# A change to a kernel

A Trainium2 kernel in Tile for eight cores. Each change is traced through the code before it is run; then its result is given, and at the end why.

## The inputs

From the reference program:

~~~python
kernel_name = 'mk_xattn_ffn_d1_seqx_r8_5b2e82'
~~~

The reference program's inputs, by name, type and shape, before any split over the cores:

~~~text
x: bfloat16 [16, 128, 128]
ctx_1024: bfloat16 [16, 128, 128]
L0_xattn_Wq: bfloat16 [128, 128]
L0_xattn_bq: bfloat16 [128]
L0_xattn_Wk: bfloat16 [128, 128]
L0_xattn_bk: bfloat16 [128]
L0_xattn_Wv: bfloat16 [128, 128]
L0_xattn_bv: bfloat16 [128]
L0_xattn_Wo: bfloat16 [128, 128]
L0_xattn_bo: bfloat16 [128]
L0_ffn_w1: bfloat16 [4, 128, 512]
L0_ffn_b1: bfloat16 [4, 512]
L0_ffn_w2: bfloat16 [4, 512, 128]
L0_ffn_b2: bfloat16 [4, 128]
L0_ffn_wr: bfloat16 [128, 4]
L0_ffn_br: bfloat16 [4]
~~~

## The kernel

This version passes the check below.

~~~python
import numpy as np
import concourse.bass as bass
import concourse.tile as tile
from concourse import mybir
BF = mybir.dt.bfloat16
F32 = mybir.dt.float32
ALU = mybir.AluOpType
ACT = mybir.ActivationFunctionType
AX = mybir.AxisListType
ET = mybir.EngineType
R8 = float(1.0 / np.sqrt(8.0))
EPS = 1e-5
CSH = 0.25
def input_shard_spec():
    sh = (("core_a", "core_b", "hbm"), None, None)
    return {"x": sh, "ctx_1024": sh}
def _bc(ap, axis, n):
    a = ap.unsqueeze(axis)
    shape = list(a.shape)
    shape[axis] = n
    return a.broadcast_to(shape)
def kernel(tc, ins, outs):
    nc = tc.nc
    out = outs[0]
    g = lambda n: ins[n]
    with (
        tc.sbuf_pool(name="sb", bufs=1) as sb,
        tc.psum_pool(name="ps", bufs=2) as ps,
    ):
        with tc.manual_schedule(engines={ET.Activation, ET.DVE, ET.PE, ET.SP, ET.Pool}):
            o_sb = body(tc, nc, g, sb, ps)
        every = [sb.tile([128, 8, 128], BF, name=f"every{b}") for b in range(2)]
        with tc.collective(replica_groups=[list(range(8))], shared_outs=[e[:] for e in every], sems=2) as cc:
            incs = [cc.remote_dma_broadcast_einops(every[b][:], o_sb[b][:], remote_sem=cc.sems[b], repeat="R p f -> S p R f") for b in range(2)]
            for b in range(2):
                cc.wait_inc(cc.sems[b], incs[b], acquire=[every[b][:]])
        for b in range(2):
            nc.sync.dma_start(out=out[:, :, :].rearrange("(r b) s d -> b s r d", b=2)[b], in_=every[b][:])
def body(tc, nc, g, sb, ps):
    V, S, PE, GP = nc.vector, nc.scalar, nc.tensor, nc.gpsimd
    def T(shape, name, dt=BF):
        return sb.tile(shape, dt, name=name)
    def P(tag, name, dt=F32):
        return ps.tile([128, 512 if dt == F32 else 1024], dt, name=name, tag=tag)
    def mm(o, l, r, start=False, stop=True):
        PE.matmul(o, l, r, start=start, stop=stop, skip_group_check=True)
    x_sb, c_sb = T([128, 2, 128], "x_sb"), T([128, 2, 128], "c_sb")
    wq, wk, wv, wo = (T([128, 128], n) for n in ("wq", "wk", "wv", "wo"))
    w1, w2 = T([128, 4, 512], "w1"), T([128, 16, 128], "w2")
    wr = T([128, 4], "wr")
    bqk = T([128, 2], "bqk")
    b1p, b2p, rowp = T([128, 512], "b1p"), T([128, 128], "b2p"), T([128, 264], "rowp")
    bvp, bop, brp = rowp[:, 0:128], rowp[:, 128:256], rowp[:, 256:260]
    D = nc.sync.dma_start
    D(out=wq[:], in_=g("L0_xattn_Wq")[:, :])
    S.dma_start(out=c_sb[:], in_=g("ctx_1024")[:, :, :].rearrange("b s d -> s b d"))
    D(out=x_sb[:], in_=g("x")[:, :, :].rearrange("b s d -> s b d"))
    S.dma_start(out=wk[:], in_=g("L0_xattn_Wk")[:, :])
    D(out=bqk[:, 1:2], in_=g("L0_xattn_bk")[:].unsqueeze(1))
    D(out=bqk[:, 0:1], in_=g("L0_xattn_bq")[:].unsqueeze(1))
    S.preload_act_table_set("natural_log_exp_and_others")
    sh = T([128, 160], "sh")
    ident = sh[:, 15:143]
    blk = T([128, 16], "blk")
    msk = T([128, 16, 16], "msk")
    kte, kto = T([128, 2, 144], "kte"), T([128, 2, 144], "kto")
    row0 = T([128, 128], "row0")
    ee = T([128, 4, 128], "ee")
    gbp = T([128, 16, 128], "gbp")
    nmk = T([128, 4, 4, 4], "nmk")
    one, on4, cen = T([128, 128], "one"), T([128, 128], "on4"), T([128, 128], "cen")
    lg = T([128, 2, 8], "lg", F32)
    mhalf, eps, ve = T([128, 1], "mhalf", F32), T([128, 1], "eps", F32), T([128, 2], "ve", F32)
    zz = T([128, 128], "zz")
    V.memset(zz[:], 0.0)
    V.memset(sh[:], 0.0)
    V.memset(blk[:], 1.0)
    V.memset(msk[:], 0.0)
    V.memset(ee[:], 0.0)
    V.memset(eps[:], EPS)
    V.memset(kte[:], 0.0)
    V.memset(kto[:], 0.0)
    V.memset(rowp[:], 0.0)
    V.memset(row0[:], 0.0)
    V.memset(row0[0:1, :], 1.0)
    V.memset(b1p[:], 0.0)
    GP.affine_select(out=sh[:], in_=sh[:], pattern=[[-1, 160]], compare_op=ALU.not_equal, fill=1.0, base=15, channel_multiplier=1)
    GP.affine_select(out=blk[:], in_=blk[:], pattern=[[-8, 16]], compare_op=ALU.is_ge, fill=0.0, base=0, channel_multiplier=1)
    GP.affine_select(out=blk[:], in_=blk[:], pattern=[[8, 16]], compare_op=ALU.is_ge, fill=0.0, base=7, channel_multiplier=-1)
    GP.affine_select(out=msk[:], in_=msk[:], pattern=[[-1, 16], [0, 16]], compare_op=ALU.is_ge, fill=-1.0e30, base=0, channel_multiplier=1)
    GP.affine_select(out=ee[:], in_=ee[:], pattern=[[-1, 4], [0, 128]], compare_op=ALU.not_equal, fill=1.0 / (128 * CSH), base=0, channel_multiplier=1)
    GP.tensor_scalar(out=cen[:], in0=ident, scalar1=-1.0 / 128, scalar2=None, op0=ALU.add)
    blkq = T([128, 16], "blkq")
    GP.tensor_scalar(out=blkq[:], in0=blk[:], scalar1=bqk[:, 0:1], scalar2=R8, op0=ALU.mult, op1=ALU.mult)
    GP.memset(mhalf[:], -0.5)
    GP.memset(on4[:], -CSH)
    GP.memset(one[:], 1.0)
    GP.memset(lg[:], -1.0e30)
    GP.memset(b2p[:], 0.0)
    GP.memset(nmk[:], 1.0)
    D(out=w1[:], in_=g("L0_ffn_w1")[:, :, :].rearrange("e d h -> d e h"))
    D(out=wv[:], in_=g("L0_xattn_Wv")[:, :])
    D(out=bvp[0:1, :], in_=g("L0_xattn_bv")[:].unsqueeze(0))
    D(out=b1p[0:4, :], in_=g("L0_ffn_b1")[:, :])
    D(out=wo[:], in_=g("L0_xattn_Wo")[:, :])
    D(out=bop[0:1, :], in_=g("L0_xattn_bo")[:].unsqueeze(0))
    D(out=w2[:], in_=g("L0_ffn_w2")[:, :, :].rearrange("e (j h) d -> h (e j) d", j=4))
    D(out=wr[:], in_=g("L0_ffn_wr")[:, :])
    D(out=brp[0:1, :], in_=g("L0_ffn_br")[:].unsqueeze(0))
    D(out=b2p[0:4, :], in_=g("L0_ffn_b2")[:, :])
    ws = T([128, 1], "ws", F32)
    wqc = T([128, 128], "wqc")
    V.tensor_reduce(out=ws[:], in_=wq[:], axis=AX.X, op=ALU.add)
    V.scalar_tensor_tensor(out=wqc[:], in0=ws[:].broadcast_to([128, 128]), scalar=-1.0 / 128, in1=wq[:], op0=ALU.mult, op1=ALU.add)
    cT, xT = T([128, 2, 128], "cT"), T([128, 2, 128], "xT")
    wkT, wvT, wqT, woT = (T([128, 128], n) for n in ("wkT", "wvT", "wqT", "woT"))
    st1 = T([128, 2, 6], "st1", F32)
    mv1 = T([128, 2, 2], "mv1", F32)
    ln1 = T([128, 2], "ln1", F32)
    std1, rst1 = T([128, 2], "std1", F32), T([128, 2], "rst1", F32)
    dmy = P("o", "dmy")
    def warm(n, t):
        for _ in range(n):
            mm(t[:, 384:512], zz[:], zz[:], start=True)
    warm(24, dmy)
    wq_p = P("tr", "wq_p", BF)
    PE.transpose(wq_p[:, 0:128], wqc[:], ident)
    S.copy(wqT[:], wq_p[:, 0:128])
    cT_p = P("tr", "cT_p", BF)
    for b in range(2):
        PE.transpose(cT_p[:, b * 128:(b + 1) * 128], c_sb[:, b, :], ident)
    V.tensor_copy(cT[:].rearrange("p b s -> p (b s)"), cT_p[:, 0:256])
    xT_p = P("o", "xT_p", BF)
    for b in range(2):
        PE.transpose(xT_p[:, b * 128:(b + 1) * 128], x_sb[:, b, :], ident)
    V.tensor_copy(xT[:].rearrange("p b s -> p (b s)"), xT_p[:, 0:256])
    wk_p = P("o", "wk_p", BF)
    PE.transpose(wk_p[:, 0:128], wk[:], ident)
    S.copy(wkT[:], wk_p[:, 0:128])
    q_p, k_p = [P("s", "q_p0"), P("s", "q_p1")], [P("h", "k_p0e"), P("h", "k_p0o"), P("o", "k_p1")]
    qT = T([128, 2, 128], "qT")
    warm(4, q_p[0])
    mm(q_p[0][:, 0:128], wqT[:], xT[:, 0, :], start=True)
    for i in range(2):
        mm(k_p[i][:, 0:128], wkT[:], cT[:, 0, :], start=True)
    mm(k_p[2][:, 0:128], wkT[:], cT[:, 1, :], start=True)
    mm(q_p[1][:, 0:128], wqT[:], xT[:, 1, :], start=True)
    for b in range(2):
        V.bn_stats(out=st1[:, b, :], in_=x_sb[:, b, :])
    for b in range(2):
        V.bn_aggr(out=mv1[:, b, :], in_=st1[:, b, :])
    V.tensor_scalar(out=kte[:, 0, 15:143], in0=k_p[0][:, 0:128], scalar1=bqk[:, 1:2], scalar2=None, op0=ALU.add)
    S.mul(qT[:, 0, :], q_p[0][:, 0:128], R8)
    S.activation(kto[:, 0, 14:142], k_p[1][:, 0:128], ACT.Identity, bias=bqk[:, 1:2])
    S.activation(ln1[:], mv1[:, :, 1], ACT.Ln, bias=eps[:])
    pr = [T([128, 16, 128], f"pr{b}") for b in range(2)]
    sc = [None, None]
    def qk_mul(b, r, u0, n):
        base = (kte, kto)[r][:, b, 2 * u0:2 * u0 + 128]
        src = bass.AP(tensor=base.tensor, offset=base.offset, ap=[base.ap[0], [2, n], [1, 128]])
        o = pr[b][:].rearrange("p (u r) s -> p r u s", r=2)[:, r, u0:u0 + n, :]
        V.tensor_tensor(out=o, in0=_bc(qT[:, b, :], 1, n), in1=src, op=ALU.mult)
    def qk_mm(b, r, u0, n):
        if sc[b] is None:
            sc[b] = P("s", f"sc{b}")
        for u in range(u0, u0 + n):
            w = 2 * u + r
            mm(sc[b][:, w * 16:w * 16 + 16], pr[b][:, w, :], blk[:], start=(w == 0), stop=False)
    dg = T([128, 2, 128], "dg")
    kb = T([128, 32], "kb")
    kbw = T([128, 2, 256], "kbw")
    v = T([128, 2, 128], "v")
    w1c = T([128, 4, 512], "w1c")
    def w1_mm(e):
        t = P("h", f"w1_p{e}")
        mm(t[:], cen[:], w1[:, e, :], start=True, stop=False)
        mm(t[:], ee[:, e, :], b1p[:])
        return t
    def w1_ev(e, t):
        S.copy(w1c[:, e, :], t[:])
    qk_mul(0, 0, 0, 8)
    qk_mul(0, 1, 0, 4)
    qk_mul(0, 1, 4, 4)
    kb_p, kbw_p = [None, None], [None, None]
    def kb_mm(b):
        kb_p[b] = P("tr", f"kb_p{b}")
        mm(kb_p[b][:, 0:16], kte[:, b, 15:143], blkq[:], start=True)
        S.copy(kb[:, b * 16:(b + 1) * 16], kb_p[b][:, 0:16])
    def kbw_seed(b):
        kbw_p[b] = P("h", f"kbw_p{b}")
        mm(kbw_p[b][:, 0:256], ident, msk[:].rearrange("p w c -> p (w c)"), start=True, stop=False)
    def kbw_mm(b):
        for w in range(16):
            mm(kbw_p[b][:, w * 16:(w + 1) * 16], sh[:, w:w + 128], kb[:, b * 16:(b + 1) * 16], stop=(w == 15))
    def kbw_ev(b):
        S.copy(kbw[:, b, :], kbw_p[b][:, 0:256])
    kb_mm(0)
    S.activation(std1[:], ln1[:], ACT.Exp, scale=0.5)
    for b in range(2):
        GP.tensor_scalar(out=dg[:, b, :], in0=ident, scalar1=std1[:, b:b + 1], scalar2=None, op0=ALU.mult)
    GP.affine_select(out=nmk[:], in_=nmk[:], pattern=[[1, 4], [0, 4], [-1, 4]], compare_op=ALU.not_equal, fill=0.0, base=0, channel_multiplier=0)
    GP.memset(gbp[:], 0.0)
    kbw_seed(0)
    kbw_seed(1)
    S.activation(kte[:, 1, 15:143], k_p[2][:, 0:128], ACT.Identity, bias=bqk[:, 1:2])
    kbw_mm(0)
    S.mul(qT[:, 1, :], q_p[1][:, 0:128], R8)
    kbw_ev(0)
    qk_mul(1, 0, 0, 8)
    qk_mm(0, 0, 0, 8)
    kb_mm(1)
    S.activation(kto[:, 1, 14:142], k_p[2][:, 0:128], ACT.Identity, bias=bqk[:, 1:2])
    qk_mm(0, 1, 0, 4)
    t0 = w1_mm(0)
    qk_mm(0, 1, 4, 4)
    mm(sc[0][:, 0:256], dg[:, 0, :], kbw[:, 0, :], stop=False)
    kbw_mm(1)
    kbw_ev(1)
    S.activation(rst1[:], ln1[:], ACT.Exp, scale=-0.5)
    wv_p = P("tr", "wv_p", BF)
    PE.transpose(wv_p[:, 0:128], wv[:], ident)
    S.copy(wvT[:].rearrange("p (d h) -> p h d", d=8), wv_p[:, 0:128].rearrange("p (h d) -> p h d", d=8))
    w1_ev(0, t0)
    nm = T([128, 2, 16], "nm")
    a = [T([128, 16, 16], f"a{b}") for b in range(2)]
    ash = [T([128, 16, 16], f"ash{b}") for b in range(2)]
    def maxes(b):
        V.tensor_reduce(out=nm[:, b, :], in_=sc[b][:, 0:256].rearrange("p (w h) -> p h w", w=16), axis=AX.X, op=ALU.max, negate=True)
        mm(sc[b][:, 0:256], ident, _bc(nm[:, b, :], 1, 16))
        S.activation(a[b][:].rearrange("p w h -> p (w h)"), sc[b][:, 0:256], ACT.Exp, scale=rst1[:, b:b + 1])
    def shifts(b):
        for h in range(2):
            ap_ = P("tr", f"ash_p{b}{h}")
            for w in range(8 * h, 8 * h + 8):
                c = (w - 8 * h) * 16
                mm(ap_[:, c:c + 16], sh[:, 30 - w:158 - w], a[b][:, w, :], start=(c == 0), stop=(c == 112))
            S.copy(ash[b][:, 8 * h:8 * h + 8, :].rearrange("p w h -> p (w h)"), ap_[:, 0:128])
    maxes(0)
    qk_mm(1, 0, 0, 8)
    qk_mul(1, 1, 0, 4)
    qk_mul(1, 1, 4, 4)
    t1 = w1_mm(1)
    v_p = P("tr", "v_p")
    for b in range(2):
        mm(v_p[:, b * 128:(b + 1) * 128], row0[:], bvp.rearrange("o (h d) -> o d h", d=8), start=True, stop=False)
        mm(v_p[:, b * 128:(b + 1) * 128], cT[:, b, :], wvT[:])
    S.copy(v[:].rearrange("p b c -> p (b c)"), v_p[:, 0:256])
    qk_mm(1, 1, 0, 4)
    shifts(0)
    qk_mm(1, 1, 4, 4)
    mm(sc[1][:, 0:256], dg[:, 1, :], kbw[:, 1, :], stop=False)
    w1_ev(1, t1)
    t2 = w1_mm(2)
    maxes(1)
    pv = [T([128, 16, 128], f"pv{b}") for b in range(2)]
    o_p = [None, None]
    def av(b, w0, n):
        if o_p[b] is None:
            o_p[b] = P("o", f"o_p{b}")
        V.tensor_tensor(
            out=pv[b][:, w0:w0 + n, :].rearrange("p w (d h) -> p w d h", h=16),
            in0=_bc(v[:, b, :].rearrange("p (d h) -> p d h", h=16), 1, n),
            in1=_bc(ash[b][:, w0:w0 + n, :], 2, 8), op=ALU.mult)
    def av_mm(b, w0, n):
        for w in range(w0, w0 + n):
            mm(o_p[b][:, 0:128], sh[:, w:w + 128], pv[b][:, w, :], start=(w == 0), stop=False)
    def sums(b):
        for w in range(16):
            mm(o_p[b][:, 128:144], ident, a[b][:, w, :], stop=(w == 15))
    rc = T([128, 2, 16], "rc", F32)
    on = T([128, 2, 128], "on")
    oT = T([128, 2, 128], "oT")
    x2_p = [None, None]
    st2, mv2, rst2 = T([128, 2, 6], "st2", F32), T([128, 2, 2], "mv2", F32), T([128, 2], "rst2", F32)
    x2 = T([128, 2, 128], "x2", F32)
    xn2, xT2 = T([128, 2, 128], "xn2"), T([128, 2, 128], "xT2")
    def norm(b):
        V.reciprocal(rc[:, b, :], o_p[b][:, 128:144])
        V.tensor_tensor(
            out=on[:, b, :].rearrange("p (h d) -> p d h", h=16),
            in0=o_p[b][:, 0:128].rearrange("p (d h) -> p d h", h=16),
            in1=_bc(rc[:, b, :], 1, 8), op=ALU.mult)
    def o_tr(b):
        t = P("tr", f"oT_p{b}", BF)
        PE.transpose(t[:, 0:128], on[:, b, :], ident)
        V.tensor_copy(oT[:, b, :], t[:, 0:128])
    def x2_seed(b):
        x2_p[b] = P("s", f"x2_p{b}")
        mm(x2_p[b][:, 0:128], ident, x_sb[:, b, :], start=True, stop=False)
        mm(x2_p[b][:, 0:128], row0[:], bop, stop=False)
    def ln2_stats(b):
        V.bn_stats(out=st2[:, b, :], in_=x2_p[b][:, 0:128])
        V.bn_aggr(out=mv2[:, b, :], in_=st2[:, b, :])
        V.tensor_scalar(out=ve[:, b:b + 1], in0=mv2[:, b, 1:2], scalar1=EPS, scalar2=None, op0=ALU.add)
        GP.tensor_tensor(out=rst2[:, b:b + 1], in0=ve[:, b:b + 1], in1=mhalf[:], op=ALU.pow)
    def ln2_norm(b):
        V.tensor_scalar(out=xn2[:, b, :], in0=x2_p[b][:, 0:128], scalar1=mv2[:, b, 0:1], scalar2=rst2[:, b:b + 1], op0=ALU.subtract, op1=ALU.mult)
    def ln2_tr(b):
        t = P("tr", f"xT2_p{b}", BF)
        PE.transpose(t[:, 0:128], xn2[:, b, :], ident)
        V.tensor_scalar(out=xT2[:, b, :], in0=t[:, 0:128], scalar1=CSH, scalar2=None, op0=ALU.add)
    gb = T([128, 4, 4], "gb")
    b1T = T([128, 4, 4], "b1T")
    rrow = T([128, 128], "rrow")
    top, hs = T([128, 2, 8], "top", F32), T([128, 2], "hs", F32)
    th, gt = T([128, 2, 4], "th", F32), T([128, 2, 4], "gt", F32)
    def router_mm(b):
        l_p = P("tr", f"l_p{b}")
        mm(l_p[:, 0:4], row0[:], brp, start=True, stop=False)
        mm(l_p[:, 0:4], on4[:], wr[:], stop=False)
        mm(l_p[:, 0:4], xT2[:, b, :], wr[:])
        return l_p
    def router(b, l_p):
        V.tensor_copy(lg[:, b, 0:4], l_p[:, 0:4])
        V.max(out=top[:, b, :], in_=lg[:, b, :])
        V.tensor_scalar(out=hs[:, b:b + 1], in0=top[:, b, 0:1], scalar1=top[:, b, 1:2], scalar2=-0.5, op0=ALU.add, op1=ALU.mult)
    def gates(b):
        S.activation(th[:, b, :], lg[:, b, 0:4], ACT.Tanh, bias=hs[:, b:b + 1])
        V.tensor_scalar(out=th[:, b, :], in0=th[:, b, :], scalar1=1.0, scalar2=0.5, op0=ALU.add, op1=ALU.mult)
        V.scalar_tensor_tensor(out=gt[:, b, :], in0=lg[:, b, 0:4], scalar=top[:, b, 1:2], in1=th[:, b, :], op0=ALU.is_ge, op1=ALU.mult)
    y_p, yv = [[], []], {}
    hT = [[T([128, 512], f"hT{b}{e}") for e in range(4)] for b in range(2)]
    acc = T([128, 2, 128], "acc", F32)
    o_sb = [T([128, 128], f"o_sb{b}") for b in range(2)]
    def hw1(b, e):
        h_p = P("h", f"h{b}{e}")
        for j in range(4):
            mm(h_p[:, j * 128:(j + 1) * 128], w1c[:, e, j * 128:(j + 1) * 128], xT2[:, b, :], start=(j == 0), stop=(j == 3))
        S.activation(hT[b][e][:], h_p[:], ACT.Gelu)
    def yw2(b, e, tag=None):
        if tag:
            y_p[b] += [(P(tag, f"y_p{b}{e}"), e)]
        t, e0 = y_p[b][-1]
        yv[b, e] = t[:, (e - e0) * 128:(e - e0 + 1) * 128]
        for j in range(4):
            mm(yv[b, e], hT[b][e][:, j * 128:(j + 1) * 128], w2[:, e * 4 + j, :], start=(e == e0 and j == 0), stop=False)
        mm(yv[b, e], ee[:, e, :], rrow[:], stop=True)
    def combine(b, e):
        V.scalar_tensor_tensor(
            out=o_sb[b][:] if e == 3 else acc[:, b, :], in0=yv[b, e], scalar=gt[:, b, e:e + 1],
            in1=x2[:, b, :] if e == 0 else acc[:, b, :], op0=ALU.mult, op1=ALU.add)
    av(0, 0, 8)
    av(0, 8, 8)
    av_mm(0, 0, 8)
    shifts(1)
    w1_ev(2, t2)
    av_mm(0, 8, 8)
    sums(0)
    x2_seed(0)
    av(1, 0, 8)
    norm(0)
    t3 = w1_mm(3)
    w1_ev(3, t3)
    av_mm(1, 0, 8)
    o_tr(0)
    wo_p = P("tr", "wo_p", BF)
    PE.transpose(wo_p[:, 0:128], wo[:], ident)
    S.copy(woT[:], wo_p[:, 0:128])
    b1T_p = P("tr", "b1T_p", BF)
    for j in range(4):
        PE.transpose(b1T_p[:, j * 128:(j + 1) * 128], b1p[:, j * 128:(j + 1) * 128], ident)
    S.copy(b1T[:], b1T_p[:, 0:512].rearrange("p (j e) -> p e j", j=4)[:, 0:4, :])
    S.preload_act_table(ACT.Gelu)
    S.activation(gb[:], b1T[:], ACT.Gelu)
    GP.tensor_tensor(out=gbp[:, :, 0:4], in0=_bc(gb[:].rearrange("p e j -> p (e j)"), 2, 4), in1=nmk[:].rearrange("p e j f -> p (e j) f"), op=ALU.mult)
    av(1, 8, 4)
    mm(x2_p[0][:, 0:128], oT[:, 0, :], woT[:])
    av_mm(1, 8, 4)
    av(1, 12, 4)
    ln2_stats(0)
    sums(1)
    x2_seed(1)
    av_mm(1, 12, 4)
    S.copy(x2[:, 0, :], x2_p[0][:, 0:128])
    norm(1)
    c_p = P("tr", "c_p")
    mm(c_p[:, 0:128], one[:], b2p[:], start=True, stop=False)
    for k in range(8):
        mm(c_p[:, 0:128], gbp[:, k, :], w2[:, k, :], stop=False)
    ln2_norm(0)
    o_tr(1)
    ln2_tr(0)
    mm(x2_p[1][:, 0:128], oT[:, 1, :], woT[:])
    hw1(0, 0)
    ln2_stats(1)
    S.copy(x2[:, 1, :], x2_p[1][:, 0:128])
    hw1(0, 1)
    l0 = router_mm(0)
    for k in range(8, 16):
        mm(c_p[:, 0:128], gbp[:, k, :], w2[:, k, :], stop=(k == 15))
    router(0, l0)
    ln2_norm(1)
    V.tensor_scalar(out=rrow[:], in0=c_p[:, 0:128], scalar1=128 * CSH, scalar2=None, op0=ALU.mult)
    hw1(0, 2)
    ln2_tr(1)
    gates(0)
    yw2(0, 0, "o")
    hw1(0, 3)
    yw2(0, 1)
    hw1(1, 0)
    yw2(0, 2, "s")
    l1 = router_mm(1)
    combine(0, 0)
    combine(0, 1)
    router(1, l1)
    hw1(1, 1)
    gates(1)
    yw2(0, 3)
    hw1(1, 2)
    combine(0, 2)
    combine(0, 3)
    yw2(1, 0, "o")
    yw2(1, 1)
    hw1(1, 3)
    yw2(1, 2, "s")
    combine(1, 0)
    combine(1, 1)
    yw2(1, 3, "tr")
    combine(1, 2)
    combine(1, 3)
    return o_sb
~~~

## The check

Each version is built for the chip and then run in the instruction-level simulator with its race detector on. The run must end, and the outputs must be finite and agree with the reference within bounds. A version can fail by a data race, a semaphore race, a deadlock, NaN or inf, wrong values, a read of memory that it has not written, or a refusal by the build. The simulator fills memory that was never written with NaN and refuses most reads of bytes that still belong to an earlier tile. Tile gives a tile its slot at its first write; tiles of one tag take their slots in the order in which the code first writes them, while other ready work may be reordered; a deadlock over slots is found when the kernel is built. The race detector takes semaphore waits and drains, with what follows from them, as order. Queue order serves between TensorE's matmuls and transposes, except in the row-tile case below; on another engine it does not order a compute instruction's write after an earlier compute instruction's read, whatever the distance. It also counts as data races, when nothing orders them, two engines on one PSUM bank and 32-partition quadrant, reads included; two matmuls from different row tiles of one tiling mode into one bank and quadrant; and two Pool instructions in which different Q7 cores both read or both write the same 16 partitions, the cores being counted from each operand's start partition. A wait on an engine's compute instruction covers its earlier compute instructions. Most reads of SBUF or PSUM bytes last written under another tensor's name are refused, padding included.

## Change 1, to the kernel above

~~~diff
--- before.py
+++ after.py
@@ -11,6 +11,15 @@
 R8 = float(1.0 / np.sqrt(8.0))
 EPS = 1e-5
 CSH = 0.25
+def _bf16_terms(x, n):
+    r = []
+    for _ in range(n):
+        b = np.float32(np.sqrt(max(x, 0.0)))
+        b = (b.view(np.uint32) & np.uint32(0xFFFF0000)).view(np.float32)
+        r.append(float(b))
+        x -= float(b) ** 2
+    return r
+EPS3 = _bf16_terms(128 * EPS, 3)
 def input_shard_spec():
     sh = (("core_a", "core_b", "hbm"), None, None)
     return {"x": sh, "ctx_1024": sh}
@@ -48,9 +57,10 @@
     wq, wk, wv, wo = (T([128, 128], n) for n in ("wq", "wk", "wv", "wo"))
     w1, w2 = T([128, 4, 512], "w1"), T([128, 16, 128], "w2")
     wr = T([128, 4], "wr")
-    bqk = T([128, 2], "bqk")
+    bqk, boc = T([128, 2], "bqk"), T([128, 1], "boc")
+    epr, bob = T([128, 4], "epr"), T([128, 128], "bob")
     b1p, b2p, rowp = T([128, 512], "b1p"), T([128, 128], "b2p"), T([128, 264], "rowp")
-    bvp, bop, brp = rowp[:, 0:128], rowp[:, 128:256], rowp[:, 256:260]
+    bvp, brp = rowp[:, 0:128], rowp[:, 128:132]
     D = nc.sync.dma_start
     D(out=wq[:], in_=g("L0_xattn_Wq")[:, :])
     S.dma_start(out=c_sb[:], in_=g("ctx_1024")[:, :, :].rearrange("b s d -> s b d"))
@@ -97,13 +107,17 @@
     GP.memset(one[:], 1.0)
     GP.memset(lg[:], -1.0e30)
     GP.memset(b2p[:], 0.0)
+    GP.memset(epr[:], 0.0)
+    for i, e in enumerate(EPS3):
+        GP.memset(epr[0:1, i:i + 1], e)
+    GP.tensor_scalar(out=bob[:], in0=one[:], scalar1=boc[:], scalar2=None, op0=ALU.mult)
     GP.memset(nmk[:], 1.0)
     D(out=w1[:], in_=g("L0_ffn_w1")[:, :, :].rearrange("e d h -> d e h"))
     D(out=wv[:], in_=g("L0_xattn_Wv")[:, :])
     D(out=bvp[0:1, :], in_=g("L0_xattn_bv")[:].unsqueeze(0))
     D(out=b1p[0:4, :], in_=g("L0_ffn_b1")[:, :])
     D(out=wo[:], in_=g("L0_xattn_Wo")[:, :])
-    D(out=bop[0:1, :], in_=g("L0_xattn_bo")[:].unsqueeze(0))
+    D(out=boc[:], in_=g("L0_xattn_bo")[:].unsqueeze(1))
     D(out=w2[:], in_=g("L0_ffn_w2")[:, :, :].rearrange("e (j h) d -> h (e j) d", j=4))
     D(out=wr[:], in_=g("L0_ffn_wr")[:, :])
     D(out=brp[0:1, :], in_=g("L0_ffn_br")[:].unsqueeze(0))
@@ -113,7 +127,8 @@
     V.tensor_reduce(out=ws[:], in_=wq[:], axis=AX.X, op=ALU.add)
     V.scalar_tensor_tensor(out=wqc[:], in0=ws[:].broadcast_to([128, 128]), scalar=-1.0 / 128, in1=wq[:], op0=ALU.mult, op1=ALU.add)
     cT, xT = T([128, 2, 128], "cT"), T([128, 2, 128], "xT")
-    wkT, wvT, wqT, woT = (T([128, 128], n) for n in ("wkT", "wvT", "wqT", "woT"))
+    wkT, wvT, wqT = (T([128, 128], n) for n in ("wkT", "wvT", "wqT"))
+    woT = T([128, 2, 128], "woT")
     st1 = T([128, 2, 6], "st1", F32)
     mv1 = T([128, 2, 2], "mv1", F32)
     ln1 = T([128, 2], "ln1", F32)
@@ -209,18 +224,16 @@
     qk_mul(1, 0, 0, 8)
     qk_mm(0, 0, 0, 8)
     kb_mm(1)
+    qk_mm(0, 1, 0, 4)
+    wv_p = P("o", "wv_p", BF)
+    PE.transpose(wv_p[:, 0:128], wv[:], ident)
+    S.copy(wvT[:].rearrange("p (d h) -> p h d", d=8), wv_p[:, 0:128].rearrange("p (h d) -> p h d", d=8))
     S.activation(kto[:, 1, 14:142], k_p[2][:, 0:128], ACT.Identity, bias=bqk[:, 1:2])
-    qk_mm(0, 1, 0, 4)
-    t0 = w1_mm(0)
     qk_mm(0, 1, 4, 4)
     mm(sc[0][:, 0:256], dg[:, 0, :], kbw[:, 0, :], stop=False)
     kbw_mm(1)
+    S.activation(rst1[:], ln1[:], ACT.Exp, scale=-0.5)
     kbw_ev(1)
-    S.activation(rst1[:], ln1[:], ACT.Exp, scale=-0.5)
-    wv_p = P("tr", "wv_p", BF)
-    PE.transpose(wv_p[:, 0:128], wv[:], ident)
-    S.copy(wvT[:].rearrange("p (d h) -> p h d", d=8), wv_p[:, 0:128].rearrange("p (h d) -> p h d", d=8))
-    w1_ev(0, t0)
     nm = T([128, 2, 16], "nm")
     a = [T([128, 16, 16], f"a{b}") for b in range(2)]
     ash = [T([128, 16, 16], f"ash{b}") for b in range(2)]
@@ -237,21 +250,23 @@
             S.copy(ash[b][:, 8 * h:8 * h + 8, :].rearrange("p w h -> p (w h)"), ap_[:, 0:128])
     maxes(0)
     qk_mm(1, 0, 0, 8)
-    qk_mul(1, 1, 0, 4)
-    qk_mul(1, 1, 4, 4)
-    t1 = w1_mm(1)
-    v_p = P("tr", "v_p")
+    qk_mul(1, 1, 0, 8)
+    v_p = P("o", "v_p")
     for b in range(2):
         mm(v_p[:, b * 128:(b + 1) * 128], row0[:], bvp.rearrange("o (h d) -> o d h", d=8), start=True, stop=False)
         mm(v_p[:, b * 128:(b + 1) * 128], cT[:, b, :], wvT[:])
+    t0 = w1_mm(0)
+    qk_mm(1, 1, 0, 8)
+    mm(sc[1][:, 0:256], dg[:, 1, :], kbw[:, 1, :], stop=False)
+    V.tensor_copy(w1c[:, 0, :], t0[:])
+    shifts(0)
     S.copy(v[:].rearrange("p b c -> p (b c)"), v_p[:, 0:256])
-    qk_mm(1, 1, 0, 4)
-    shifts(0)
-    qk_mm(1, 1, 4, 4)
-    mm(sc[1][:, 0:256], dg[:, 1, :], kbw[:, 1, :], stop=False)
+    t1 = w1_mm(1)
+    maxes(1)
     w1_ev(1, t1)
-    t2 = w1_mm(2)
-    maxes(1)
+    wo_p = P("h", "wo_p")
+    mm(wo_p[:, 0:128], wo[:], ident, start=True)
+    mm(wo_p[:, 128:256], wo[:], cen[:])
     pv = [T([128, 16, 128], f"pv{b}") for b in range(2)]
     o_p = [None, None]
     def av(b, w0, n):
@@ -271,7 +286,7 @@
     on = T([128, 2, 128], "on")
     oT = T([128, 2, 128], "oT")
     x2_p = [None, None]
-    st2, mv2, rst2 = T([128, 2, 6], "st2", F32), T([128, 2, 2], "mv2", F32), T([128, 2], "rst2", F32)
+    sq, rst2 = T([128, 131], "sq"), T([128, 2], "rst2", F32)
     x2 = T([128, 2, 128], "x2", F32)
     xn2, xT2 = T([128, 2, 128], "xn2"), T([128, 2, 128], "xT2")
     def norm(b):
@@ -285,16 +300,20 @@
         PE.transpose(t[:, 0:128], on[:, b, :], ident)
         V.tensor_copy(oT[:, b, :], t[:, 0:128])
     def x2_seed(b):
-        x2_p[b] = P("s", f"x2_p{b}")
-        mm(x2_p[b][:, 0:128], ident, x_sb[:, b, :], start=True, stop=False)
-        mm(x2_p[b][:, 0:128], row0[:], bop, stop=False)
+        t = x2_p[b] = P("s", f"x2_p{b}")
+        mm(t[:, 0:128], ident, x_sb[:, b, :], start=True, stop=False)
+        mm(t[:, 128:256], xT[:, b, :], cen[:], stop=False)
+        mm(t[:, 0:128], bob[:], ident, stop=False)
+        mm(t[:, 128:256], bob[:], cen[:], stop=False)
+        mm(t[:, 256:259], row0[:], epr[:, 0:3], stop=False)
+    def x2_mm(b):
+        mm(x2_p[b][:, 0:256], oT[:, b, :], woT[:].rearrange("p c d -> p (c d)"))
     def ln2_stats(b):
-        V.bn_stats(out=st2[:, b, :], in_=x2_p[b][:, 0:128])
-        V.bn_aggr(out=mv2[:, b, :], in_=st2[:, b, :])
-        V.tensor_scalar(out=ve[:, b:b + 1], in0=mv2[:, b, 1:2], scalar1=EPS, scalar2=None, op0=ALU.add)
+        S.activation(sq[:], x2_p[b][:, 128:259], ACT.Square, scale=float(1.0 / np.sqrt(128.0)), accum_out=ve[:, b:b + 1])
         GP.tensor_tensor(out=rst2[:, b:b + 1], in0=ve[:, b:b + 1], in1=mhalf[:], op=ALU.pow)
+        S.copy(x2[:, b, :], x2_p[b][:, 0:128])
     def ln2_norm(b):
-        V.tensor_scalar(out=xn2[:, b, :], in0=x2_p[b][:, 0:128], scalar1=mv2[:, b, 0:1], scalar2=rst2[:, b:b + 1], op0=ALU.subtract, op1=ALU.mult)
+        V.tensor_scalar(out=xn2[:, b, :], in0=x2_p[b][:, 128:256], scalar1=rst2[:, b:b + 1], scalar2=None, op0=ALU.mult)
     def ln2_tr(b):
         t = P("tr", f"xT2_p{b}", BF)
         PE.transpose(t[:, 0:128], xn2[:, b, :], ident)
@@ -318,7 +337,7 @@
         S.activation(th[:, b, :], lg[:, b, 0:4], ACT.Tanh, bias=hs[:, b:b + 1])
         V.tensor_scalar(out=th[:, b, :], in0=th[:, b, :], scalar1=1.0, scalar2=0.5, op0=ALU.add, op1=ALU.mult)
         V.scalar_tensor_tensor(out=gt[:, b, :], in0=lg[:, b, 0:4], scalar=top[:, b, 1:2], in1=th[:, b, :], op0=ALU.is_ge, op1=ALU.mult)
-    y_p, yv = [[], []], {}
+    yv = {}
     hT = [[T([128, 512], f"hT{b}{e}") for e in range(4)] for b in range(2)]
     acc = T([128, 2, 128], "acc", F32)
     o_sb = [T([128, 128], f"o_sb{b}") for b in range(2)]
@@ -327,14 +346,14 @@
         for j in range(4):
             mm(h_p[:, j * 128:(j + 1) * 128], w1c[:, e, j * 128:(j + 1) * 128], xT2[:, b, :], start=(j == 0), stop=(j == 3))
         S.activation(hT[b][e][:], h_p[:], ACT.Gelu)
-    def yw2(b, e, tag=None):
-        if tag:
-            y_p[b] += [(P(tag, f"y_p{b}{e}"), e)]
-        t, e0 = y_p[b][-1]
-        yv[b, e] = t[:, (e - e0) * 128:(e - e0 + 1) * 128]
+    def yseed(b, es, tag):
+        t = P(tag, f"y_p{b}{es[0]}")
+        for k, e in enumerate(es):
+            yv[b, e] = t[:, k * 128:(k + 1) * 128]
+            mm(yv[b, e], ee[:, e, :], rrow[:], start=(k == 0), stop=False)
+    def yw2(b, e):
         for j in range(4):
-            mm(yv[b, e], hT[b][e][:, j * 128:(j + 1) * 128], w2[:, e * 4 + j, :], start=(e == e0 and j == 0), stop=False)
-        mm(yv[b, e], ee[:, e, :], rrow[:], stop=True)
+            mm(yv[b, e], hT[b][e][:, j * 128:(j + 1) * 128], w2[:, e * 4 + j, :], stop=(j == 3))
     def combine(b, e):
         V.scalar_tensor_tensor(
             out=o_sb[b][:] if e == 3 else acc[:, b, :], in0=yv[b, e], scalar=gt[:, b, e:e + 1],
@@ -342,63 +361,59 @@
     av(0, 0, 8)
     av(0, 8, 8)
     av_mm(0, 0, 8)
+    sums(0)
     shifts(1)
+    av_mm(0, 8, 8)
+    t2 = w1_mm(2)
+    S.copy(woT[:].rearrange("p c d -> p (c d)"), wo_p[:, 0:256])
+    S.preload_act_table(ACT.Gelu)
     w1_ev(2, t2)
-    av_mm(0, 8, 8)
-    sums(0)
     x2_seed(0)
     av(1, 0, 8)
     norm(0)
-    t3 = w1_mm(3)
-    w1_ev(3, t3)
+    av(1, 8, 8)
     av_mm(1, 0, 8)
     o_tr(0)
-    wo_p = P("tr", "wo_p", BF)
-    PE.transpose(wo_p[:, 0:128], wo[:], ident)
-    S.copy(woT[:], wo_p[:, 0:128])
+    sums(1)
     b1T_p = P("tr", "b1T_p", BF)
     for j in range(4):
         PE.transpose(b1T_p[:, j * 128:(j + 1) * 128], b1p[:, j * 128:(j + 1) * 128], ident)
-    S.copy(b1T[:], b1T_p[:, 0:512].rearrange("p (j e) -> p e j", j=4)[:, 0:4, :])
-    S.preload_act_table(ACT.Gelu)
-    S.activation(gb[:], b1T[:], ACT.Gelu)
+    S.activation(gb[:], b1T_p[:, 0:512].rearrange("p (j e) -> p e j", j=4)[:, 0:4, :], ACT.Gelu)
     GP.tensor_tensor(out=gbp[:, :, 0:4], in0=_bc(gb[:].rearrange("p e j -> p (e j)"), 2, 4), in1=nmk[:].rearrange("p e j f -> p (e j) f"), op=ALU.mult)
-    av(1, 8, 4)
-    mm(x2_p[0][:, 0:128], oT[:, 0, :], woT[:])
-    av_mm(1, 8, 4)
-    av(1, 12, 4)
+    x2_mm(0)
+    av_mm(1, 8, 8)
     ln2_stats(0)
-    sums(1)
+    t3 = w1_mm(3)
+    w1_ev(3, t3)
     x2_seed(1)
-    av_mm(1, 12, 4)
-    S.copy(x2[:, 0, :], x2_p[0][:, 0:128])
+    c_p = P("o", "c_p")
+    mm(c_p[:, 0:128], one[:], b2p[:], start=True, stop=False)
+    for k in range(6):
+        mm(c_p[:, 0:128], gbp[:, k, :], w2[:, k, :], stop=False)
     norm(1)
-    c_p = P("tr", "c_p")
-    mm(c_p[:, 0:128], one[:], b2p[:], start=True, stop=False)
-    for k in range(8):
-        mm(c_p[:, 0:128], gbp[:, k, :], w2[:, k, :], stop=False)
     ln2_norm(0)
     o_tr(1)
     ln2_tr(0)
-    mm(x2_p[1][:, 0:128], oT[:, 1, :], woT[:])
+    x2_mm(1)
+    ln2_stats(1)
     hw1(0, 0)
-    ln2_stats(1)
-    S.copy(x2[:, 1, :], x2_p[1][:, 0:128])
     hw1(0, 1)
     l0 = router_mm(0)
-    for k in range(8, 16):
+    for k in range(6, 16):
         mm(c_p[:, 0:128], gbp[:, k, :], w2[:, k, :], stop=(k == 15))
+    V.tensor_scalar(out=rrow[:], in0=c_p[:, 0:128], scalar1=128 * CSH, scalar2=None, op0=ALU.mult)
     router(0, l0)
     ln2_norm(1)
-    V.tensor_scalar(out=rrow[:], in0=c_p[:, 0:128], scalar1=128 * CSH, scalar2=None, op0=ALU.mult)
     hw1(0, 2)
     ln2_tr(1)
     gates(0)
-    yw2(0, 0, "o")
+    yseed(0, (0, 1), "o")
+    yw2(0, 0)
     hw1(0, 3)
     yw2(0, 1)
     hw1(1, 0)
-    yw2(0, 2, "s")
+    yseed(0, (2, 3), "s")
+    yw2(0, 2)
     l1 = router_mm(1)
     combine(0, 0)
     combine(0, 1)
@@ -409,13 +424,16 @@
     hw1(1, 2)
     combine(0, 2)
     combine(0, 3)
-    yw2(1, 0, "o")
+    yseed(1, (0, 1), "o")
+    yw2(1, 0)
     yw2(1, 1)
     hw1(1, 3)
-    yw2(1, 2, "s")
+    yseed(1, (2,), "s")
+    yseed(1, (3,), "tr")
+    yw2(1, 2)
     combine(1, 0)
     combine(1, 1)
-    yw2(1, 3, "tr")
+    yw2(1, 3)
     combine(1, 2)
     combine(1, 3)
     return o_sb
~~~

### Trace

1. Hunks in order.
   - `_bf16_terms`/`EPS3`: three host floats.
   - `boc [128,1]`, `epr [128,4]` and `bob [128,128]` appear; `bop` goes, and `brp` moves to `rowp[:, 128:132]`.
   - Pool: memsets of `epr`, then a `tensor_scalar` writing `bob` from `one` and `boc`.
   - The `bo` DMA now targets `boc`. `woT` becomes `[128,2,128]`.
   - `wv_p` moves from tag "tr" to "o" and goes earlier; `t0` moves later; the std/`kbw` evacuations swap.
   - `v_p` goes to "o", `qk_mul(1,1,..)` is merged, `w1c[:,0]` is evacuated on Vector, and `wo_p` goes to tag "h" with two matmuls.
   - `x2_seed`, `x2_mm`, `ln2_stats` and `ln2_norm` use columns 0:259 of the "s" bank.
   - `yseed`/`yw2`: the bias seed moves to the front of the accumulation group.
   - Main sequence: `c_p` goes to "o", the split becomes 6/10, and `gb` is read straight from PSUM.

2. `EPS3`: x = 128·1e-5 = 0.00128. The first term is about 0.0357, truncated to bf16, and x − b² stays ≥ 0, so `max(x, 0.0)` never hides an error. Each term has its low 16 bits cleared, so the bf16 memset stores it exactly. `epr` is zeroed whole and then its row 0 is written at columns 0, 1, 2 on the same engine. `row0[:]` has ones in row 0 only, so `epr[:, 0:3]` is broadcast to all partitions. Correct.

3. `brp = rowp[:, 128:132]`: `V.memset(rowp[:], 0.0)` covers 264 columns, and the DMA to `brp[0:1, :]` follows it. The reader is `router_mm`, much later. Closed.

4. `bob`: who writes `boc` before it is read? The added line is `GP.tensor_scalar(out=bob[:], in0=one[:], scalar1=boc[:], ...)`. `one` is set by `GP.memset(one[:], 1.0)` a few lines above. The only writer of `boc` in the kernel is `D(out=boc[:], in_=g("L0_xattn_bo")[:].unsqueeze(1))`, which stands after `GP.memset(nmk[:], 1.0)` and after the DMAs of `w1`, `wv`, `bvp`, `b1p` and `wo`. So in code order the read precedes the first write. No memset of `boc` exists.

5. Could the order come right by itself? Dependencies follow the order in which instructions are written, so the DMA, written later, becomes a write after the read: it must wait for `bob`, not the other way round. The section is also under `manual_schedule` for Pool and SP. The comparable line is `blkq`, which reads `bqk[:, 0:1]`; there `D(out=bqk[:, 0:1], ...)` stands near the top, before it. The old `bop` path was likewise safe, because its matmul reader comes long after the DMA. For `boc`, therefore, the Pool instruction reads 128 partitions of never-written bytes on every schedule. The simulator holds NaN there; the value would go through `bob` into both halves of `x2_p`. This is a certain fault.

6. "o" (two slots), in the order of first writes: dmy, xT_p, wk_p, k_p1, wv_p, v_p, o_p0, o_p1, c_p, y_p00, y_p10. `v_p` on B needs the last read of `k_p[2]`, the `kto[:, 1, ...]` activation, which is placed earlier. `o_p0` needs the last read of `k_p[2]`, the `kto[:, 1, ...]` activation, also earlier. `c_p` needs `norm(0)`, and `y_p00` needs `norm(1)`; both precede. No cycle.

7. "h": k_p0e, k_p0o, kbw0, kbw1, t0, t1, wo_p, t2, t3, then the h tiles. `t0` waits for `kbw_ev(0)`, `wo_p` for the `w1c[:, 0]` Vector copy, `t2` for `w1_ev(1)`, `t3` for the `woT` copy. Each is written before the tile that needs it. Four tags of two banks make eight banks, as the PSUM has.

8. `wo_p`: the first matmul has `start=True` and clears the bank's bits; the second, on columns 128:256 with start False, finds clear bits and overwrites. By the Trainium skill's page "PSUM — Partial Sum Buffer", a matmul without `first_mm` overwrites where the bit is clear. The result is `wo.T` beside its mean-centred form. Closed.

9. `x2_seed`: one start on 0:128; the first writes to 128:256 and 256:259 overwrite, and later ones add. `xT.T @ cen` is x minus its row mean; `bob.T @ ident` would be bo along the row, had `bob` been valid. `x2_mm` adds 256 columns. Square scaled by 1/√128 over 128:259 sums to variance + EPS. The accumulator `ve` is fp32, and Pool reads only SBUF for the power. The algebra holds.

10. `yseed`: for e pair (0,1), k=0 starts and k=1 overwrites clear bits; `yw2` adds four matmuls. `rrow` is now written before the first `yseed`. `yseed(1, (2,), "s")` needs the "s" slot of `x2_p1`, whose last read, `ln2_norm(1)`, comes earlier. `gb` reads bf16 PSUM on ScalarE, a legal read. These places are sound.

11. Weighing: one fault, met early and on every schedule: `bob` is computed from `boc` before the only write of `boc`. It should appear as a read of never-written memory; if that check let it through, NaN in `bob` would spread to the outputs. Forecast: failure by an unwritten read.

Verdict before the run: it reads memory that it has not written, or goes out of bounds (chance of passing: 3 in 100).

### Result

The version read memory that it had not written, or went out of bounds.

~~~text
concourse.bass_interp.WorkerFailure: Worker process crashed during simulation: 1 (exit code 1), 2 (exit code 1), 3 (exit code 1), 4 (exit code 1), 5 (exit code 1), 6 (exit code 1), 7 (exit code 1), 8 (exit code 1)
Worker 1 raised RuntimeError: Attempt to read data for sbuf tensor boc_112 (id: 16) accessed memory that's uninitialized
(The other workers' errors are in this exception's `raised`, and on stderr.)
~~~

## Trying a fix

Step 4 of the trace found this fault. The uninitialized `boc_112` is its `boc`, which `GP.tensor_scalar` reads into `bob` ahead of the only DMA into it. The repair moves that DMA up beside the `bqk` loads; `blkq` shows the same pattern in correct order.

~~~diff
--- before.py
+++ after.py
@@ -69,4 +69,5 @@
     D(out=bqk[:, 1:2], in_=g("L0_xattn_bk")[:].unsqueeze(1))
     D(out=bqk[:, 0:1], in_=g("L0_xattn_bq")[:].unsqueeze(1))
+    D(out=boc[:], in_=g("L0_xattn_bo")[:].unsqueeze(1))
     S.preload_act_table_set("natural_log_exp_and_others")
     sh = T([128, 160], "sh")
@@ -118,5 +119,4 @@
     D(out=b1p[0:4, :], in_=g("L0_ffn_b1")[:, :])
     D(out=wo[:], in_=g("L0_xattn_Wo")[:, :])
-    D(out=boc[:], in_=g("L0_xattn_bo")[:].unsqueeze(1))
     D(out=w2[:], in_=g("L0_ffn_w2")[:, :, :].rearrange("e (j h) d -> h (e j) d", j=4))
     D(out=wr[:], in_=g("L0_ffn_wr")[:, :])
~~~

The DMA writes all 128 partitions of `boc` before the Pool read in code order, so the read waits for it. The DMA waits on nothing earlier, and no tile or space is added. The slot orders of tags "o", "h", "s" and "tr" show no cycle. What remains is a fault that the early stop hid, most likely in the values of the Square statistics or in a PSUM group; the algebra there holds. Chance of passing: 88 in 100.

The patched version passed the check.

The patched version passed, which bears out the missing earlier write of `boc` and shows no second fault under the check; it was not run on a chip. The patch cures the fault and keeps every part of the change. It gives up only the `bo` load's later place on the SP queue: it now stands ahead of the `w1` load. Leaving the load where the change put it and moving the `bob` instruction below it would be another mend.

## Why change 1 failed

The rule that decides the case is Tile's, as step 5 uses it: dependencies follow the order in which accesses are written, so a read of a tile with no earlier write waits for no write of it, and a load written later is ordered behind the read.

In the first kernel the bias went to `bop`. `V.memset(rowp[:], 0.0)` and the DMA both preceded its matmul reader in `x2_seed`.

A chip would be harmed too: as the code stands, the Pool instruction takes whatever bytes lie in `boc` before the bias arrives, so both halves of `x2_p` get a wrong bias (not run).

The trace in hindsight. The forecast was right, by the right cause, found in steps 4 and 5.

Two small slips, neither bearing on the result. Step 1 says "the std/`kbw` evacuations swap"; the line that changes places with `kbw_ev(1)` is the `rst1` activation, and `std1` stays. Step 2 gives the first term as "about 0.0357"; the root is 0.03578, and truncated to bf16 it is 146/4096 = 0.03564.

The slot chains of steps 6 and 7 recount correctly. The failing version had come through the build, where a deadlock over slots is found, and the patched version keeps those lines. The trace named no second fault, and the passing run showed none.

To carry over. When a change adds or moves a read or a write of a tile, check that the bytes each read takes are written by instructions that stand earlier in the code: under Tile, a write that stands after the read, by DMA or by an engine, is ordered behind it.
